# Softmax and gated linear attention layer followed by routed experts

A Trainium2 kernel in raw Bass, and a series of changes to it. Each change is traced through the code, then its result is given.

The kernel runs 16 groups (4 batches by 4 key-value heads) of 4 chunks of 128 tokens, with `u = C * g + c` numbering the chunks, and sends the tokens through 8 routed experts. PE, Scalar, Vector, Pool and SP each hold their own program, in which early and late groups are unrolled and, on Vector as printed, the middle ones run in a `Fori` loop. Semaphores are the order between engines; many, such as `s_kT`, `s_wta`, `s_o` and `s_gl`, are counted along the chunks. PSUM is divided into `S`, `PR`, `OA` and the single-bank `MS`, which holds gate sums, transposed keys, output sums and state sums in turn. Some SBUF buffers lie on the bytes of a released one, among them `wT_hi` on `wT`, and `wT_lo` on `stage`.

## The inputs

The reference program's inputs, by name, type and shape:

~~~text
L0_attn_hidden_states: float32 [4, 512, 256]
L0_attn_Wq: float32 [256, 2048]
L0_attn_Wk: float32 [256, 512]
L0_attn_Wv: float32 [256, 512]
L0_attn_Wo: float32 [2048, 256]
L0_ffn_gate_w: float32 [8, 256]
L0_ffn_w_gate: float32 [8, 256, 176]
L0_ffn_w_up: float32 [8, 256, 176]
L0_ffn_w_down: float32 [8, 176, 256]
~~~

## The kernel

This version passes the check below. Parts that the changes do not touch are left out, as marked.

~~~python
from contextlib import ExitStack
import concourse.bass as bass
from concourse import mybir
F32 = mybir.dt.float32
F32R = mybir.dt.float32r
I32 = mybir.dt.int32
BF16 = mybir.dt.bfloat16
ALU = mybir.AluOpType
ACT = mybir.ActivationFunctionType
AX_X = mybir.AxisListType.X
P128 = 128
B, N, HID = 4, 512, 256
H, KV, D = 16, 4, 128
GQ = H // KV
C = N // P128
NG = B * KV
NU = NG * C
KT2 = HID // P128
QKV = GQ * D + 2 * D
QK = GQ * D + D
GATE_NORM = 16.0
GCLAMP = 80.0 * GATE_NORM
EPS = 1e-5
E, F = 8, 176
TILES = B * N // P128
TPB = N // P128
PEEL = 7
ROUTE = NG - 8
SETS = ((0, 3 * TPB), (3 * TPB, TILES))
SLOT_TILES = [((b - a) * P128 * 2 + E * (P128 - 1)) // P128 for a, b in SETS]
NT_A, NT_B = SLOT_TILES
NT = NT_A + NT_B
MOST = [b - a for a, b in SETS]
GUW = KT2 * 2 * F
DNW = 2 * HID
TAIL = F - P128
NEG = -1.0e30
POOL_FROM = 1
HEAD = KV
WJOB = QKV
def later(eng, sem, value):
    if isinstance(value, int) and value <= 0:
        return
    eng.wait_ge(sem, value)
def tri(c):
    return c * (c + 1) // 2
def layer_kernel(nc, x_rows, x_cols, wqkv, wo_in, wgu, wdn, gate, rope_cos, rope_sin, cmat, cmask, slot_x, slot_y, out):
    with ExitStack() as ctx:
        def sb(name, shape, dt):
            return ctx.enter_context(nc.sbuf_tensor(name, shape, dt))
        def pb(name, shape):
            return ctx.enter_context(nc.psum_tensor(name, shape, F32))
        def sem(name):
            return ctx.enter_context(nc.semaphore(name))
        with nc.sbuf_tensor("w_hi", [P128, KV * KT2 * QKV], F32R) as w_hi, \
                nc.sbuf_tensor("w_lo", [P128, KV * KT2 * QKV], F32R) as w_lo:
            pass
        gu_w = sb("gu_w", [P128, E, GUW], F32)
        spare = sb("spare", [P128, KV * KT2 * QKV - E * GUW], F32)
        dn_w = sb("dn_w", [P128, E, DNW], F32)
        spare2 = sb("spare2", [P128, KV * KT2 * QKV - E * DNW], F32)
        wo_hi = sb("wo_hi", [P128, H * HID], F32R)
        wo_lo = sb("wo_lo", [P128, H * HID], F32R)
        with nc.sbuf_tensor("stage", [P128, 2, WJOB], F32) as stage:
            pass
        wT_lo = sb("wT_lo", [P128, C - 1, GQ * P128], F32R)
        acc = sb("acc", [P128, TILES, HID], F32)
        cos = sb("cos", [P128, C, D], F32)
        sin = sb("sin", [P128, C, D], F32)
        gate_w = sb("gate_w", [P128, KT2 * E], F32)
        cm = sb("cm", [P128, 3 * P128 + 2 + MOST[0] + NT_A + TILES * E], F32)
        ident = cm[:, 0:128]
# ... lines 73 to 95 left out
        rq_lo = sb("rq_lo", [P128, GQ * P128], F32R)
        KT_hi = sb("KT_hi", [P128, C * P128], F32R)
        KT_lo = sb("KT_lo", [P128, C * P128], F32R)
        qdT = sb("qdT", [P128, 2, GQ * P128], F32)
        kdT = sb("kdT", [P128, P128], F32)
        pr = sb("pr", [P128, GQ, N], F32)
        with nc.sbuf_tensor("wT", [P128, C, GQ * P128], F32) as wT:
            pass
        wT_hi = sb("wT_hi", [P128, C, GQ * P128], F32R)
        am = sb("am", [P128, GQ * P128], F32)
        oT_hi = sb("oT_hi", [P128, GQ * P128], F32R)
        oT_lo = sb("oT_lo", [P128, GQ * P128], F32R)
        V = sb("V", [P128, C, D], F32)
        V_hi = sb("V_hi", [P128, C - 1, D], F32R)
        V_lo = sb("V_lo", [P128, C - 1, D], F32R)
        U = sb("U", [P128, D], F32)
        Ut = sb("Ut", [P128, D], F32)
        Us = sb("Us", [P128, D], F32)
        eg = sb("eg", [P128, 2, 2 * P128 + 2], F32)
        gc = sb("gc", [P128, P128 + 2], F32)
        gl = sb("gl", [P128, D], F32)
        nabs = sb("nabs", [P128, D], F32)
        eabs = nabs
        lnp = nabs
        nmx = sb("nmx", [P128, GQ + 1], F32)
        se = sb("se", [P128, GQ + 1], F32)
        rse = sb("rse", [P128, 2, GQ + 1], F32)
        nm = sb("nm", [P128, GQ], F32)
        ls = sb("ls", [P128, GQ], F32)
        rl = sb("rl", [P128, GQ], F32)
# ... lines 126 to 170 left out
        S = pb("S", [P128, 4, 512])
        PR = pb("PR", [P128, 1024])
        OA = pb("OA", [P128, 512])
        MS = pb("MS", [P128, 512])
# ... lines 175 to 195 left out
        s_xg = [sem(f"s_xg{i}") for i in range(4)]
        s_tx, s_xT, s_gu, s_sg, s_h = (sem(n) for n in ("s_tx", "s_xT", "s_gu", "s_sg", "s_h"))
        s_th, s_hT, s_dn, s_yo, s_pad = (sem(n) for n in ("s_th", "s_hT", "s_dn", "s_yo", "s_pad"))
        s_y = [sem(f"s_y{i}") for i in range(3)]
        s_yg = [sem(f"s_yg{i}") for i in range(4)]
        s_us = sem("s_us")
        s_vhi, s_vlo, s_wtl = (sem(n) for n in ("s_vhi", "s_vlo", "s_wtl"))
        s_c0, s_cb, s_nmr, s_xo, s_out = (sem(n) for n in ("s_c0", "s_cb", "s_nmr", "s_xo", "s_out"))
        wv_hi = w_hi[:, :].rearrange("p (v n) -> p v n", v=KV)
        wv_lo = w_lo[:, :].rearrange("p (v n) -> p v n", v=KV)
        def proj_jobs(v):
            return [(wqkv[:, v, a:a + WJOB], wv_hi[:, v, a:a + WJOB], wv_lo[:, v, a:a + WJOB]) for a in (0, WJOB)]
        wo_jobs = [(wo_in[:, a:b], wo_hi[:, a:b], wo_lo[:, a:b]) for a, b in
                   ((a, min(a + WJOB, H * HID)) for a in range(H * HID // 2, H * HID, WJOB))]
        jobs = proj_jobs(1) + proj_jobs(2) + wo_jobs[0:2] + proj_jobs(3) + wo_jobs[2:]
        n_attn = len(jobs)
        def jobs_of(g, c):
            u = C * g + c
            return () if u == 1 else (0, 1) if u == 0 else (u,) if u < n_attn else ()
        PROJ_NEEDS = {0: 2, 1: 4, 2: 8}
        STATS_AT = {1: 0, 2: 1, 3: 2, 5: 3, 6: 4, 7: 5, 9: 6, 10: 7, 14: 8, 15: 9, 17: 10, 18: 11}
        TURN_AT = {k + 1: t for k, t in STATS_AT.items()}
        LOGITS_AT = {k + 2: t for k, t in STATS_AT.items()}
        COMPARE_AT = {("late", 9): 0, ("late", 13): 1, ("mid", 21): 2}
        RANK_AT = {("late", 10): 0, ("late", 14): 1, ("late", 21): 2}
        EXP_AT = {10: 0, 14: 1, 22: 2}
        COUNT_AT, PREFIX_AT, BASES_AT = ("mid", 22), 23, ("late", 23)
        SLOTS_AT = {("mid", 24): 0, ("mid", 25): 1}
        SEND_AT = {25: (0, 2), 26: (2, 4), 27: (4, 6), 28: (6, 8), 29: (8, 10), 30: (10, 12)}
        def route_step(g, c):
            return C * (g - ROUTE) + c if g >= ROUTE else None
        def job_stage(j):
            return stage[:, j % 2, 0:jobs[j][0].shape[1]]
        GU_IN = {18: (0, 2), 22: (2, 4), 26: (4, 6), 30: (6, 8)}
        DN_IN = {18: (0, 3), 22: (3, 6), 26: (6, 8)}
        def last_kv(e, width):
            return min((width * (e + 1) - 1) // (KT2 * QKV), KV - 1)
        def expert_cols(t, e, a, b):
            return t[:, bass.ds(e, 1), a:b].rearrange("p o n -> p (o n)")
        def slot_rows(t, q):
            if q < NT_A:
                return t[0][q * P128:(q + 1) * P128, :]
            return t[1][(q - NT_A) * P128:(q - NT_A + 1) * P128, :]
        def stored(q, s):
            return 16 * len([i for i in range(q) if i % 3 == s])
# ... lines 241 to 245 left out
        def x_tile(g, c):
            return ((g + c // C) // KV if isinstance(g, int) else HEAD // KV) * C + c % C
        def renews(g):
            return isinstance(g, int) and g < NG - 1 and (g + 1) % KV == 0
        def kv_of(g, c):
            g2 = g + c // C
            return g2 % KV
        def tile_of(g, c):
            return ((g + c // C) // KV) * C + c % C
        def acc_tile(g, c):
            t = tile_of(g, c)
            if isinstance(t, int):
                return acc[:, t, :]
            return acc[:, bass.ds(t, 1), :].rearrange("p o n -> p (o n)")
        def in_halves(g):
            return not (isinstance(g, int) and g < HEAD)
        def kv_count(g, c):
            return 3 * g + c + 1 if c >= 0 else 3 * g + min(c + 1, 0)
        block = ctx.enter_context(nc.Block())
        @block.sync
        def _(sp):
            def load_x(g, c):
# ... lines 268 to 271 left out
            def load_job(j):
                later(sp, s_jlo, j - 1)
                sp.dma_start(job_stage(j), jobs[j][0]).then_inc(s_job[j % 2], 16)
# ... lines 275 to 300 left out
            def clear_slots(s, a, b):
                sp.dma_start(slot_x[s].rearrange("(n p) d -> p n d", p=P128)[:, a:b, :],
                             zero[:, :].rearrange("p (o n) -> p o n", o=1).to_broadcast([P128, b - a, HID])).then_inc(s_zf, 16)
# ... lines 304 to 313 left out
            def store_slots(q):
                sp.wait_ge(s_yo, q + 1)
                sp.dma_start(slot_rows(slot_y, q), yo[:, q % 3, :]).then_inc(s_y[q % 3], 16)
# ... lines 317 to 344 left out
        def _(pe):
# ... lines 346 to 361 left out
                                         start=(i == 0), stop=(i == len(steps) - 1))
                last.then_inc(s_proj, 1)
            def gate_sums(g, c):
                u = C * g + c
                cc = c % C
                pe.wait_ge(s_gl, u + 1)
                later(pe, s_kT, 3 * u)
                if c - 2 < C - 1:
                    later(pe, s_kvr, 3 * g + c - 1)
                pe.matmul(MS[:, 0:128], gmat, gl[:, :], start=True, stop=True)
                pe.matmul(MS[:, 128:130], gl[:, :], halves, start=True, stop=True).then_inc(s_g, 1)
            def turn(g, c, has_next):
                u = C * g + c
# ... lines 375 to 387 left out
                pe.transpose(MS[:, 0:128], rp[:, par, 512:640], ident)
                pe.transpose(MS[:, 128:256], qd[:, par, 512:640], ident).then_inc(s_trk, 1)
            def score(g, c):
                u = C * g + c
                n = P128 * (c + 1)
                later(pe, s_wta, 6 * g + tri(c - 1) if c else 6 * g)
                later(pe, s_wtd, u)
                for h in range(GQ):
                    pe.matmul(S[:, h, n - 128:n], maskb[:, 0, :], maskb[:, 1, :], start=True, stop=False, skip_group_check=True)
                pe.wait_ge(s_rqT, u + 1)
                pe.wait_ge(s_kT, 3 * u + 3)
                if c:
                    pe.wait_ge(s_rql, 3 * g + c)
                whole, split = ((rqT, k0T),), ((rq_hi, KT_hi), (rq_hi, KT_lo), (rq_lo, KT_hi))
                for h in range(GQ):
                    steps = split if c else whole
                    for i, (q, k) in enumerate(steps):
                        last = pe.matmul(S[:, h, 0:n], q[:, h * 128:(h + 1) * 128], k[:, 0:n], start=False,
                                         stop=(i == len(steps) - 1), skip_group_check=True)
                    if h % 2:
                        last.then_inc(s_sc, 1)
            def gla_matrix(g, c):
                u = C * g + c
                later(pe, s_oTl, u)
                pe.wait_ge(s_qdT, u + 1)
                pe.matmul(OA[:, :], kdT[:, :], qdT[:, c % 2, :], start=True, stop=True).then_inc(s_at, 1)
            def output(g, c):
                u = C * g + c
                kv = kv_of(g, c)
                pe.wait_ge(s_oTl, u + 1)
                steps = [(h, o, w) for h in range(GQ) for o, w in ((oT_hi, wo_hi), (oT_hi, wo_lo), (oT_lo, wo_hi))]
                for i, (h, o, w) in enumerate(steps):
                    a = (kv * GQ + h) * HID
                    r = w[:, a:a + HID] if isinstance(a, int) else w[:, bass.ds(a, HID)]
                    last = pe.matmul(MS[:, 0:HID], o[:, h * 128:(h + 1) * 128], r, start=(i == 0), stop=(i == len(steps) - 1))
                last.then_inc(s_op, 1)
# ... lines 424 to 430 left out
            def gather(g, c, has_next, k=None):
                u = C * g + c
                pe.wait_ge(s_am, u + 1)
                if k in TURN_AT:
                    pe.wait_ge(s_xe, TURN_AT[k] + 1)
                if c:
                    pe.wait_ge(s_U, 3 * g + c)
                    pe.matmul(OA[:, :], U[:, :], qdT[:, c % 2, :], start=True, stop=False)
                pe.wait_ge(s_v, u + 1)
                if c and in_halves(g):
                    pe.wait_ge(s_vlo, 3 * g + c - 3 * HEAD)
                for j in range(c):
                    pe.wait_ge(s_wta, 6 * g + tri(c - 1) + j + 1)
                    if in_halves(g):
                        pe.matmul(OA[:, :], V_hi[:, j, :], wT_hi[:, j, :], start=False, stop=False)
                        pe.matmul(OA[:, :], V_lo[:, j, :], wT_hi[:, j, :], start=False, stop=False)
                        pe.wait_ge(s_wtl, 6 * g + tri(c - 1) + j + 1 - 6 * HEAD)
                        pe.matmul(OA[:, :], V_hi[:, j, :], wT_lo[:, j, :], start=False, stop=False)
                    else:
                        pe.matmul(OA[:, :], V[:, j, :], wT[:, j, :], start=False, stop=False)
                pe.wait_ge(s_wtd, u + 1)
                last = pe.matmul(OA[:, :], V[:, c, :], wT[:, c, :], start=(c == 0), stop=True)
                last.then_inc(s_o, 1)
                if c < C - 1:
                    pe.wait_ge(s_kT, 3 * (u + 2))
                    pe.matmul(MS[:, 384:512], qd[:, c % 2, 512:640], V[:, c, :], start=True, stop=True).then_inc(s_kv, 1)
            def turn_tokens(a, b, to):
                pe.wait_ge(s_x1a, b)
                for i in range(b - a):
                    for k in range(KT2):
                        last = pe.transpose(to[:, (KT2 * i + k) * 128:(KT2 * i + k + 1) * 128],
                                            acc[:, a + i, k * 128:(k + 1) * 128], ident)
                last.then_inc(s_xt, 1)
# ... lines 464 to 469 left out
            def prefix(s, to):
# ... lines 471 to 475 left out
                pe.matmul(to[:, b - a:b - a + E], ones[:, :], run[:, a:b].rearrange("p (e t) -> p e t", e=E)[:, :, m - 1],
                          start=True, stop=True).then_inc(s_pf, 1)
            def step(g, c, first=False, last=False, k=None):
                n1, n2 = not (last and c >= 3), not (last and c >= 2)
                score(g, c)
                if c:
                    gla_matrix(g, c)
                if n1 and c != 1:
                    gate_sums(g, c + 1)
                if n2:
                    if c == 2 and isinstance(g, int) and g < HEAD:
                        pe.wait_ge(s_jlo, PROJ_NEEDS.get(g, n_attn))
                    if c == 0:
                        project(g, c + 2, lambda: gla_matrix(g, c), at=2)
                    elif c == 1:
                        project(g, c + 2, lambda: gate_sums(g, c + 1), at=4)
                    else:
                        project(g, c + 2)
                if n1:
                    pe.wait_ge(s_gc, C * g + c + 2)
                else:
                    pe.wait_ge(s_kvr, 3 * NG)
                if k in LOGITS_AT:
                    pe.wait_ge(s_gate, 16)
                    pe.wait_ge(s_xe, LOGITS_AT[k] + 1)
                    logits(x1T[:, LOGITS_AT[k] % 2 * 256:], 1, MS[:, 256:384])
                if k == PREFIX_AT:
                    prefix(0, MS[:, 256:384])
                if not (first and c == 0):
                    output(g - 1 if c == 0 else g, C - 1 if c == 0 else c - 1)
                if not n1:
                    turn_x(0)
                    turn_x(1)
                turn_weights(g, c)
                if k in TURN_AT:
                    pe.wait_ge(s_am, C * g + c + 1)
                    turn_tokens(TURN_AT[k], TURN_AT[k] + 1, OA)
                if n1:
                    turn(g, c + 1, n2)
                gather(g, c, n1, k)
            def xside(q):
                return PR[:, (q % 2) * 512:(q % 2) * 512 + 256]
# ... lines 518 to 600 left out
        def _(act):
            def o_out(g, c):
                u = C * g + c
                act.wait_ge(s_o, u + 1)
                later(act, s_op, u)
                nc.scalar.copy(oT_hi[:, :], OA[:, :]).then_inc(s_oT, 1)
            def job_high(j):
                act.wait_ge(s_job[j % 2], 16 * (j // 2 + 1))
                nc.scalar.copy(jobs[j][1], job_stage(j)).then_inc(s_jhi, 1)
# ... lines 610 to 633 left out
            def copy_out(g, c):
                u = C * g + c
                act.wait_ge(s_proj, u + 1)
                later(act, s_v, u - 3)
                nc.scalar.copy(qkv[:, c % C, :], PR[:, 0:QKV]).then_inc(s_cp, 1)
            def features(g, c):
                u = C * g + c
                par = c % 2
                act.wait_ge(s_mx, u + 1)
                later(act, s_qd, 2 * (u - 1))
                later(act, s_re, u)
                for h in range(GQ + 1):
                    last = nc.scalar.activation(eqk[:, par, h * 128:(h + 1) * 128], qkv[:, c % C, h * 128:(h + 1) * 128],
                                                ACT.Exp, bias=nmx[:, h:h + 1], scale=1.0, accum_out=se[:, h:h + 1])
                last.then_inc(s_eq, 1)
            def gate_logs(g, c):
                u = C * g + c
                act.wait_ge(s_cp, u + 1)
                later(act, s_gl, u)
                nc.scalar.activation(nabs[:, :], qkv[:, c % C, 512:640], ACT.Abs).then_inc(s_na, 1)
                act.wait_ge(s_na, u + 1)
                nc.scalar.activation(eabs[:, :], nabs[:, :], ACT.Exp, scale=-1.0).then_inc(s_ea, 1)
                act.wait_ge(s_ea, u + 1)
                nc.scalar.activation(lnp[:, :], eabs[:, :], ACT.Ln, bias=1.0).then_inc(s_ln, 1)
            def weights_out(g, c):
                u = C * g + c
                later(act, s_o, u)
                for j in range(c):
                    act.wait_ge(s_pt, 10 * g + tri(c) + j + 1)
                    nc.scalar.copy(wT_hi[:, j, :] if in_halves(g) else wT[:, j, :], S[:, j, :]).then_inc(s_wta, 1)
            def q_out(g, c):
                u = C * g + c
                act.wait_ge(s_trq, u + 1)
                later(act, s_sc, 2 * u)
                nc.scalar.copy(rq_hi[:, :] if c % C else rqT[:, :], PR[:, 0:512]).then_inc(s_rqT, 1)
            def qd_out(g, c):
                u = C * g + c
                act.wait_ge(s_trd, u + 1)
                later(act, s_o, u - 1)
                nc.scalar.copy(qdT[:, c % 2, :], PR[:, 512:1024]).then_inc(s_qdT, 1)
            def step(g, c, first=False, last=False, k=None):
                n1, n2 = not (last and c >= 3), not (last and c >= 2)
                if c != 1 and not (first and c == 0):
                    o_out(g - 1 if c == 0 else g, C - 1 if c == 0 else c - 1)
                if c:
                    carry_state(g, c)
                if k in EXP_AT:
                    router_exp(EXP_AT[k])
                if isinstance(g, int):
                    for j in jobs_of(g, c):
                        job_high(j)
                exps(g, c)
                if n1:
                    exp_gates(g, c + 1)
                if n2:
                    copy_out(g, c + 2)
                if not n1:
                    x_out(0)
                    x_out(1)
                if first and c:
                    act.wait_ge(s_splo, 3 if c == 1 else 4)
                weights_out(g, c)
                if k in TURN_AT:
                    tokens_out(TURN_AT[k], x1T[:, TURN_AT[k] % 2 * 256:(TURN_AT[k] % 2 + 1) * 256], OA[:, 0:256])
                if n1:
                    q_out(g, c + 1)
                    qd_out(g, c + 1)
                if c == 0:
                    gate_logs(g, c + 2)
                    o_out(g, c)
                if n2:
                    features(g, c + 2)
                if n2 and c:
                    gate_logs(g, c + 2)
            def tokens_out(p, to, src):
                act.wait_ge(s_xt, p + 1)
                nc.scalar.copy(to, src).then_inc(s_xe, 1)
            def router_exp(n):
                act.wait_ge(s_lx, n + 1)
                nc.scalar.activation(pe_[:, TPB * n:TPB * (n + 1), :], lx[:, :, :], ACT.Exp).then_inc(s_pe, 1)
            def x_out(q):
                act.wait_ge(s_tx, q + 1)
                nc.scalar.copy(xT[:, q % 2, :], PR[:, (q % 2) * 512:(q % 2) * 512 + 256]).then_inc(s_xT, 1)
            def silu(q):
                act.wait_ge(s_gu, q + 1)
                nc.scalar.activation(sg[:, q % 2, :], S[:, q % 2, 0:F], ACT.Silu).then_inc(s_sg, 1)
            def h_out(q):
                act.wait_ge(s_th, q + 1)
                nc.scalar.copy(hT[:, q % 2, :], S[:, 2 + q % 2, 0:256]).then_inc(s_hT, 1)
            def y_out(q):
                act.wait_ge(s_dn, q + 1)
                later(act, s_y[q % 3], 16 * (q // 3))
                nc.scalar.copy(yo[:, q % 3, :], OA[:, 0:HID]).then_inc(s_yo, 1)
            def norm2(n, i):
                a = acc[:, TPB * n + i, :]
                act.wait_ge(s_nmr, 2 * n + i // 2 + 1)
                nc.scalar.activation(a, a, ACT.Identity, bias=nmr[:, i:i + 1], scale=rstd[2][:, i:i + 1]).then_inc(s_xo, 1)
            def wo_high(i):
                a = slice(i * 1024, (i + 1) * 1024)
                nc.scalar.copy(wo_hi[:, a], wTf[:, a]).then_inc(s_sphi, 1)
            act.preload_act_table_set("natural_log_exp_and_others")
            for i in range(KT2):
                act.wait_ge(s_w0[i], 16)
                nc.scalar.copy(w_hi[:, i * QKV:(i + 1) * QKV], prf[:, i * QKV:(i + 1) * QKV]).then_inc(s_sphi, 1)
            copy_out(0, 0)
            features(0, 0)
            gate_logs(0, 0)
            copy_out(0, 1)
            exp_gates(0, 0)
            q_out(0, 0)
            features(0, 1)
            qd_out(0, 0)
            gate_logs(0, 1)
            act.wait_ge(s_wor, 16)
            wo_high(0)
            for c in range(C):
                step(0, c, first=True)
                if c == 0:
                    wo_high(1)
# ... lines 753 to 785 left out
        def _(dve):
            def exp_view(t):
                return t.rearrange("p (h d) -> p h d", d=128)
            def o_low(g, c):
                dve.wait_ge(s_oT, C * g + c + 1)
                nc.vector.tensor_tensor(oT_lo[:, :], OA[:, :], oT_hi[:, :].bitcast(F32), ALU.subtract).then_inc(s_oTl, 1)
# ... lines 792 to 816 left out
            def normalise(g, c, pair):
# ... lines 818 to 824 left out
                nc.vector.tensor_tensor(pr[:, h, 0:n], S[:, h, 0:n], rl[:, h].rearrange("p (h o) -> p h o", o=1)
                                        .to_broadcast([P128, 2, n]), ALU.mult).then_inc(s_pn, 1)
            def clamp_gates(g, c):
                u = C * g + c
                w = P128 + 2
                dve.wait_ge(s_g, u + 1)
                later(dve, s_eg, 2 * u)
                nc.vector.tensor_scalar(gc[:, 0:w], MS[:, 0:w], -GCLAMP, GCLAMP, ALU.max, ALU.min).then_inc(s_gc, 1)
            def decay(g, c):
                u = C * g + c
                par = c % 2
                dve.wait_ge(s_eg, 2 * (u + 1))
                dve.wait_ge(s_re, u + 1)
                later(dve, s_trk, u - 1)
                if (c - 2) % C < C - 1:
                    later(dve, s_kv, kv_count(g, c - 2))
                for h in range(GQ + 1):
                    e = eg[:, par, 0:128] if h < GQ else eg[:, par, 130:258]
                    done = nc.vector.scalar_tensor_tensor(out=qd[:, par, h * 128:(h + 1) * 128],
                                                          in0=eqk[:, par, h * 128:(h + 1) * 128],
                                                          scalar=rse[:, par, h:h + 1], in1=e, op0=ALU.mult, op1=ALU.mult)
                    if h >= GQ - 1:
                        done.then_inc(s_qd, 1)
            def add_output(g, c):
# ... lines 849 to 851 left out
                nc.vector.scalar_tensor_tensor(out=a, in0=MS[:, 0:HID], scalar=0.5, in1=a, op0=ALU.mult,
                                               op1=ALU.add).then_inc(s_acc, 1)
            def prepare(g, c):
                u = C * g + c
                x = qkv[:, c % C, 0:QK]
                dve.wait_ge(s_cp, u + 1)
                later(dve, s_eq, u)
                nc.vector.tensor_reduce(nmx[:, :], exp_view(x), AX_X, ALU.max, negate=True).then_inc(s_mx, 1)
            def weights_low(g, c):
                u = C * g + c
                later(dve, s_o, u)
                for j in range(c):
                    dve.wait_ge(s_wta, 6 * g + tri(c - 1) + j + 1)
                    nc.vector.tensor_tensor(wT_lo[:, j, :], S[:, j, :], wT_hi[:, j, :].bitcast(F32), ALU.subtract).then_inc(s_wtl, 1)
            def add_gla(g, c):
                u = C * g + c
                dve.wait_ge(s_pt, 10 * g + tri(c) + c + 1)
                dve.wait_ge(s_am, u + 1)
                later(dve, s_o, u)
                nc.vector.tensor_tensor(wT[:, c, :], S[:, c, :], am[:, :], ALU.add).then_inc(s_wtd, 1)
            def wo_low(i):
                dve.wait_ge(s_sphi, i + 3)
                a = slice(i * 1024, (i + 1) * 1024)
                nc.vector.tensor_tensor(wo_lo[:, a], wTf[:, a], wo_hi[:, a].bitcast(F32), ALU.subtract).then_inc(s_splo, 1)
            def k_out(g, c):
                u = C * g + c
                dve.wait_ge(s_trk, u + 1)
                later(dve, s_sc, 2 * u)
                later(dve, s_at, u)
                a = slice((c % C) * 128, (c % C + 1) * 128)
                if c % C == 0:
                    nc.vector.tensor_copy(k0T[:, :], MS[:, 0:128])
                nc.vector.tensor_copy(KT_hi[:, a], MS[:, 0:128]).then_inc(s_kT, 1)
                nc.vector.tensor_copy(kdT[:, :], MS[:, 128:256]).then_inc(s_kT, 1)
                dve.wait_ge(s_kT, 3 * u + 1)
                nc.vector.tensor_tensor(KT_lo[:, a], MS[:, 0:128], KT_hi[:, a].bitcast(F32), ALU.subtract).then_inc(s_kT, 1)
            def q_low(g, c):
                u = C * g + c
                if c % C:
                    dve.wait_ge(s_rqT, u + 1)
                    nc.vector.tensor_tensor(rq_lo[:, :], PR[:, 0:512], rq_hi[:, :].bitcast(F32), ALU.subtract).then_inc(s_rql, 1)
            def feature_sums(g, c):
                u = C * g + c
# ... lines 895 to 898 left out
            def gate_out(g, c):
# ... lines 900 to 902 left out
                nc.vector.scalar_tensor_tensor(out=gl[:, :], in0=qkv[:, c % C, 512:640], scalar=0.0, in1=lnp[:, :],
                                               op0=ALU.min, op1=ALU.subtract).then_inc(s_gl, 1)
            routed = [0]
            def link(ins):
# ... lines 907 to 909 left out
            def norm_stats(which, t):
                nc.vector.bn_stats(st[which][:, t % TPB, :], acc[:, t, :]).then_inc(s_bn[which], 1)
            def moments(t):
# ... lines 913 to 916 left out
                dve.wait_ge(s_bn[1], 2 * t + 2)
                nc.vector.tensor_scalar(ve[1][:, t % TPB:t % TPB + 1], mv[1][:, t % TPB, 1:2], EPS, None, ALU.add).then_inc(s_ve[1], 1)
            def logits_in(a, b, src, count):
                dve.wait_ge(s_lgm, count)
                nc.vector.tensor_copy(lg[:, a:b, :].rearrange("p a e -> p (a e)"), src).then_inc(s_lgc, 1)
            def of_set(t, s):
                a, b = SETS[s][0] * E, SETS[s][1] * E
                return t[:, a:b].rearrange("p (e t) -> p t e", e=E)
# ... lines 925 to 1009 left out
            def step(g, c, first=False, last=False, k=None):
                n1, n2 = not (last and c >= 3), not (last and c >= 2)
                if c > 1:
                    o_low(g, c - 1)
                if c:
                    update_state(g, c)
                score_max(g, c, 0)
                if c == 0 and not first:
                    o_low(g - 1, C - 1)
                score_max(g, c, 1)
                if c == 1:
                    feature_sums(g, c + 1)
                if c:
                    mask_gla(g, c)
                if n1 and c == 1:
                    clamp_gates(g, c + 1)
                normalise(g, c, 0)
                if n1 and c != 1:
                    clamp_gates(g, c + 1)
                normalise(g, c, 1)
                if c == 0:
                    mask_gla(g, c)
                if k is not None:
                    beside("mid", k)
                if k in LOGITS_AT or k == PREFIX_AT:
                    dve.wait_ge(s_op, C * g + c)
                if k in LOGITS_AT:
                    t = LOGITS_AT[k]
                    logits_in(t, t + 1, MS[:, 256:256 + E], t + 1)
                if k == PREFIX_AT:
                    prefix_in(0, MS[:, 256:384])
                if first and c == 0:
                    wo_low(0)
                else:
                    add_output(g - 1 if c == 0 else g, C - 1 if c == 0 else c - 1)
                if n2 and c:
                    prepare(g, c + 2)
                if first and c in (0, 2):
                    dve.wait_ge(s_splo, 4 if c else 3)
                if in_halves(g):
                    weights_low(g, c)
                add_gla(g, c)
                if n1:
                    k_out(g, c + 1)
                    q_low(g, c + 1)
                if c == 0:
                    prepare(g, c + 2)
                    o_low(g, c)
                    gate_out(g, c + 2)
                if k is not None:
                    beside("late", k)
                if n2 and c:
                    feature_sums(g, c + 2)
                    gate_out(g, c + 2)
                if first and c == 1:
                    wo_low(1)
# ... lines 1066 to 1078 left out
            def multiply(q):
                dve.wait_ge(s_sg, q + 1)
                nc.vector.tensor_tensor(hbuf[:, q % 2, 0:F], sg[:, q % 2, :], S[:, q % 2, F:2 * F], ALU.mult).then_inc(s_h, 1)
            def combine(t):
                a = acc[:, t, :]
# ... lines 1084 to 1087 left out
                nc.vector.scalar_tensor_tensor(out=a, in0=yg[:, t % 4, 1, :], scalar=wts[:, 1, t:t + 1], in1=a, op0=ALU.mult,
                                               op1=ALU.add).then_inc(s_cb, 1)
                dve.wait_ge(s_cb, t + 1)
                norm_stats(2, t)
            def moments2(n, h):
# ... lines 1093 to 1097 left out
                dve.wait_ge(s_bn[2], 2 * TPB * n + 4 * h + 4)
                nc.vector.tensor_scalar(ve[2][:, i], mv[2][:, i, 1], EPS, None, ALU.add).then_inc(s_ve[2], 1)
            def shift2(n, h):
                i = slice(2 * h, 2 * h + 2)
                dve.wait_ge(s_rs[2], 2 * n + h + 1)
                nc.vector.scalar_tensor_tensor(out=nmr[:, i], in0=mv[2][:, i, 0], scalar=-1.0, in1=rstd[2][:, i],
                                               op0=ALU.mult, op1=ALU.mult).then_inc(s_nmr, 1)
            for i in range(KT2):
                dve.wait_ge(s_sphi, i + 1)
                a = slice(i * QKV, (i + 1) * QKV)
                nc.vector.tensor_tensor(w_lo[:, a], prf[:, a], w_hi[:, a].bitcast(F32), ALU.subtract).then_inc(s_splo, 1)
            dve.wait_ge(s_cst, 64)
            prepare(0, 0)
# ... lines 1111 to 1115 left out
            k_out(0, 0)
            feature_sums(0, 1)
            gate_out(0, 1)
            dve.wait_ge(s_xin, 16)
            for c in range(C):
                step(0, c, first=True)
            for g in range(1, HEAD):
                for c in range(C):
                    step(g, c)
            with dve.Fori(HEAD, PEEL) as g:
                for c in range(C):
                    step(g, c)
            dve.wait_ge(s_tab, 2)
            for g in range(PEEL, NG):
                for c in range(C):
                    step(g, c, last=g == NG - 1, k=route_step(g, c))
            o_low(NG - 1, C - 1)
            dve.wait_ge(s_trk, NU)
            nc.vector.memset(hbuf[:, :, F:2 * P128], 0.0).then_inc(s_pad, 1)
            multiply(0)
# ... lines 1136 to 1181 left out
        def _(pool):
            def rotate(g, c):
                u = C * g + c
                x4 = qkv[:, c % C, 0:QK].rearrange("p (h w d) -> p h w d", w=2, d=64)
                pool.wait_ge(s_cp, u + 1)
                later(pool, s_rp, u)
                later(pool, s_trk, u - 1)
                for t, src, to in ((cos, x4, rp[:, c % 2, :]), (sin, x4[:, :, ::-1, :], rt[:, :])):
                    tab = t[:, c % C, :].rearrange("p (o w d) -> p o w d", o=1, w=2).to_broadcast([P128, GQ + 1, 2, 64])
                    nc.gpsimd.tensor_tensor(to.rearrange("p (h w d) -> p h w d", w=2, d=64), src, tab,
                                            ALU.mult).then_inc(s_rt, 1)
                pool.wait_ge(s_rt, 2 * (u + 1))
                nc.gpsimd.tensor_tensor(rp[:, c % 2, :], rp[:, c % 2, :], rt[:, :], ALU.add).then_inc(s_rp, 1)
            def weigh_features(g, c):
                u = C * g + c
                par = c % 2
                pool.wait_ge(s_re, u + 1)
                e = eqk[:, par, :].rearrange("p (h d) -> p h d", d=128)
                nc.gpsimd.tensor_tensor(e, e, rse[:, par, :].rearrange("p (h o) -> p h o", o=1)
                                        .to_broadcast([P128, GQ + 1, 128]), ALU.mult).then_inc(s_wf, 1)
            def decay(g, c):
                u = C * g + c
                par = c % 2
                pool.wait_ge(s_wf, u + 1 - POOL_FROM)
                pool.wait_ge(s_eg, 2 * (u + 1))
                later(pool, s_trk, u - 1)
                if (c - 2) % C < C - 1:
                    later(pool, s_kv, kv_count(g, c - 2))
                nc.gpsimd.tensor_tensor(qd[:, par, 0:512].rearrange("p (h d) -> p h d", d=128),
                                        eqk[:, par, 0:512].rearrange("p (h d) -> p h d", d=128),
                                        eg[:, par, 0:128].rearrange("p (o d) -> p o d", o=1).to_broadcast([P128, GQ, 128]),
                                        ALU.mult).then_inc(s_qd, 1)
                nc.gpsimd.tensor_tensor(qd[:, par, 512:640], eqk[:, par, 512:640], eg[:, par, 130:258],
                                        ALU.mult).then_inc(s_qd, 1)
            def move_v(g, c):
                nc.gpsimd.tensor_copy(V[:, c, :], qkv[:, c, 640:768]).then_inc(s_v, 1)
            def split_v(g, c):
                n = 3 * g + c + 1 - 3 * HEAD
                nc.gpsimd.tensor_scalar(V_hi[:, c, :], qkv[:, c, 640:768], 1.0, 0.0, ALU.mult, ALU.add).then_inc(s_vhi, 1)
                pool.wait_ge(s_vhi, n)
                nc.gpsimd.tensor_tensor(V_lo[:, c, :], qkv[:, c, 640:768], V_hi[:, c, :].bitcast(F32), ALU.subtract).then_inc(s_vlo, 1)
            def x_wait(g, c):
                b = x_tile(g, c) // C
                pool.wait_ge(s_xr[c % 2], 16 * (2 * b + c % C // 2 + 1))
                later(pool, s_proj, C * (KV * b - 1) + c % C + 1)
            def x_split(g, c):
                u = C * g + c
                hi, lo, raw = xs_hi[:, c % C, :, :], xs_lo[:, c % C, :, :], xraw[:, c % 2, :, :]
                nc.gpsimd.tensor_scalar(hi, raw, 1.0, 0.0, ALU.mult, ALU.add).then_inc(s_xhs, 1)
                pool.wait_ge(s_xhs, x_tile(g, c) + 1)
                nc.gpsimd.tensor_tensor(lo, raw, hi.bitcast(F32), ALU.subtract).then_inc(s_xls, 1)
            def split(j):
                hi, lo = jobs[j][1:]
                pool.wait_ge(s_jhi, j + 1)
                nc.gpsimd.tensor_tensor(lo, job_stage(j), hi.bitcast(F32), ALU.subtract).then_inc(s_jlo, 1)
            def step(g, c, first=False, last=False, k=None):
                pool.wait_ge(s_cp, C * g + c + 1)
                later(pool, s_o, C * g + c)
                if not (last and c == 3):
                    weigh_features(g, c + 1)
                move_v(g, c)
                if not (last and c == 3):
                    decay(g, c + 1)
                if in_halves(g) and c < C - 1:
                    split_v(g, c)
                if not (last and c >= 2):
                    rotate(g, c + 2)
                if renews(g):
                    x_wait(g, c + 4)
                    x_split(g, c + 4)
                if isinstance(g, int):
                    for j in jobs_of(g, c):
                        split(j)
                if k in STATS_AT:
                    norm1(STATS_AT[k])
                if k in SEND_AT:
                    for t in range(*SEND_AT[k]):
                        send(t)
            def norm1(t):
                i = slice(t % TPB, t % TPB + 1)
                pool.wait_ge(s_ve[1], t + 1)
                nc.gpsimd.tensor_tensor(rstd[1][:, i], ve[1][:, i], neghalf[:, i], ALU.pow).then_inc(s_rs[1], 1)
                pool.wait_ge(s_rs[1], t + 1)
                nc.gpsimd.tensor_scalar(acc[:, t, :], acc[:, t, :], mv[1][:, t % TPB, 0:1], rstd[1][:, i],
                                        ALU.subtract, ALU.mult).then_inc(s_x1a, 1)
            def send(t):
                s = 0 if t < SETS[0][1] else 1
                if t == SETS[s][0]:
                    pool.wait_ge(s_sl, s + 1)
                    pool.wait_ge(s_zf, 64)
                    pool.wait_ge(s_x1a, SETS[s][1])
                for r in range(2):
                    nc.gpsimd.indirect_dma_start(slot_x[s], bass.IndirectOffsetOnAxis(ap=sloti[:, r, t:t + 1], axis=0),
                                                 acc[:, t, :], None).then_inc(s_sent[s], 16)
            def fetch(t):
                if t == 0 or t == SETS[1][0]:
                    for i in range(3):
                        pool.wait_ge(s_y[i], stored(NT_A if t == 0 else NT, i))
                later(pool, s_cb, t - 3)
                for r in range(2):
# ... lines 1282 to 1328 left out
def kernel(L0_attn_hidden_states, L0_attn_Wq, L0_attn_Wk, L0_attn_Wv, L0_attn_Wo, L0_ffn_gate_w, L0_ffn_w_gate,
# ... lines 1330 to 1334 left out
    def by_kv(w, heads):
        return w.reshape(KT2, P128, KV, heads * D).transpose(1, 2, 0, 3)
# ... lines 1337 to 1339 left out
    def per_expert(w):
        return np.asarray(w).reshape(E, KT2, P128, F)
# ... lines 1342 to 1356 left out
    starts = np.concatenate([np.tile(np.arange(m) > 0, E) for m in MOST])
# ... lines 1358 to 1366 left out
    for name, a in named.items():
        a = np.ascontiguousarray(a)
        arrays["in_" + name] = a
        aps[name] = nc.dram_tensor("in_" + name, a.shape, mybir.dt.from_np(a.dtype), kind="ExternalInput").ap()
    out = nc.dram_tensor("out_0", (B, N, HID), F32, kind="ExternalOutput").ap()
    slot_x = [nc.dram_tensor(f"slot_x{i}", (n * P128, HID), F32).ap() for i, n in enumerate(SLOT_TILES)]
    slot_y = [nc.dram_tensor(f"slot_y{i}", (n * P128, HID), F32).ap() for i, n in enumerate(SLOT_TILES)]
# ... lines 1374 to 1377 left out
~~~

## The check

Each version is built for the chip and then run in the instruction-level simulator with its race detector on. The run must end, and the outputs must be finite and agree with the reference within bounds. A version can fail by a data race (a PSUM bank conflict among them), a semaphore race, a deadlock, NaN or inf, wrong values, a read of memory that it has not written, or a refusal by the build. The simulator fills memory that was never written with NaN and refuses most reads of bytes that still belong to an earlier tile.

## Change 1, to the kernel above

~~~diff
--- before.py
+++ after.py
@@ -200,6 +200,7 @@
         s_yg = [sem(f"s_yg{i}") for i in range(4)]
         s_us = sem("s_us")
         s_vhi, s_vlo, s_wtl = (sem(n) for n in ("s_vhi", "s_vlo", "s_wtl"))
+        s_kd = sem("s_kd")
         s_c0, s_cb, s_nmr, s_xo, s_out = (sem(n) for n in ("s_c0", "s_cb", "s_nmr", "s_xo", "s_out"))
         wv_hi = w_hi[:, :].rearrange("p (v n) -> p v n", v=KV)
         wv_lo = w_lo[:, :].rearrange("p (v n) -> p v n", v=KV)
@@ -365,7 +366,8 @@
                 u = C * g + c
                 cc = c % C
                 pe.wait_ge(s_gl, u + 1)
-                later(pe, s_kT, 3 * u)
+                later(pe, s_kT, 2 * u)
+                later(pe, s_kd, u)
                 if c - 2 < C - 1:
                     later(pe, s_kvr, 3 * g + c - 1)
                 pe.matmul(MS[:, 0:128], gmat, gl[:, :], start=True, stop=True)
@@ -395,7 +397,7 @@
                 for h in range(GQ):
                     pe.matmul(S[:, h, n - 128:n], maskb[:, 0, :], maskb[:, 1, :], start=True, stop=False, skip_group_check=True)
                 pe.wait_ge(s_rqT, u + 1)
-                pe.wait_ge(s_kT, 3 * u + 3)
+                pe.wait_ge(s_kT, 2 * u + 2)
                 if c:
                     pe.wait_ge(s_rql, 3 * g + c)
                 whole, split = ((rqT, k0T),), ((rq_hi, KT_hi), (rq_hi, KT_lo), (rq_lo, KT_hi))
@@ -410,6 +412,7 @@
                 u = C * g + c
                 later(pe, s_oTl, u)
                 pe.wait_ge(s_qdT, u + 1)
+                pe.wait_ge(s_kd, u + 1)
                 pe.matmul(OA[:, :], kdT[:, :], qdT[:, c % 2, :], start=True, stop=True).then_inc(s_at, 1)
             def output(g, c):
                 u = C * g + c
@@ -452,7 +455,8 @@
                 last = pe.matmul(OA[:, :], V[:, c, :], wT[:, c, :], start=(c == 0), stop=True)
                 last.then_inc(s_o, 1)
                 if c < C - 1:
-                    pe.wait_ge(s_kT, 3 * (u + 2))
+                    pe.wait_ge(s_kT, 2 * (u + 2))
+                    pe.wait_ge(s_kd, u + 2)
                     pe.matmul(MS[:, 384:512], qd[:, c % 2, 512:640], V[:, c, :], start=True, stop=True).then_inc(s_kv, 1)
             def turn_tokens(a, b, to):
                 pe.wait_ge(s_x1a, b)
@@ -671,6 +675,11 @@
                 act.wait_ge(s_trd, u + 1)
                 later(act, s_o, u - 1)
                 nc.scalar.copy(qdT[:, c % 2, :], PR[:, 512:1024]).then_inc(s_qdT, 1)
+            def kd_out(g, c):
+                u = C * g + c
+                act.wait_ge(s_trk, u + 1)
+                later(act, s_at, u)
+                nc.scalar.copy(kdT[:, :], MS[:, 128:256]).then_inc(s_kd, 1)
             def step(g, c, first=False, last=False, k=None):
                 n1, n2 = not (last and c >= 3), not (last and c >= 2)
                 if c != 1 and not (first and c == 0):
@@ -698,6 +707,7 @@
                 if n1:
                     q_out(g, c + 1)
                     qd_out(g, c + 1)
+                    kd_out(g, c + 1)
                 if c == 0:
                     gate_logs(g, c + 2)
                     o_out(g, c)
@@ -743,6 +753,7 @@
             q_out(0, 0)
             features(0, 1)
             qd_out(0, 0)
+            kd_out(0, 0)
             gate_logs(0, 1)
             act.wait_ge(s_wor, 16)
             wo_high(0)
@@ -877,13 +888,11 @@
                 u = C * g + c
                 dve.wait_ge(s_trk, u + 1)
                 later(dve, s_sc, 2 * u)
-                later(dve, s_at, u)
                 a = slice((c % C) * 128, (c % C + 1) * 128)
                 if c % C == 0:
                     nc.vector.tensor_copy(k0T[:, :], MS[:, 0:128])
                 nc.vector.tensor_copy(KT_hi[:, a], MS[:, 0:128]).then_inc(s_kT, 1)
-                nc.vector.tensor_copy(kdT[:, :], MS[:, 128:256]).then_inc(s_kT, 1)
-                dve.wait_ge(s_kT, 3 * u + 1)
+                dve.wait_ge(s_kT, 2 * u + 1)
                 nc.vector.tensor_tensor(KT_lo[:, a], MS[:, 0:128], KT_hi[:, a].bitcast(F32), ALU.subtract).then_inc(s_kT, 1)
             def q_low(g, c):
                 u = C * g + c
~~~

The copy of `MS[:, 128:256]` into `kdT` moves from `k_out` on the Vector engine to a new `kd_out` on the Scalar engine, counted by `s_kd`, and `s_kT` now counts two per chunk. Two things are to be checked: whether every reader of `kdT` and every rewrite of `MS[:, 128:256]` is ordered by `s_kd`, and whether `kd_out` runs once per chunk without a circular wait.

`gla_matrix` is the printed reader of `kdT`; it waits `s_kd` at `u + 1`, and `kd_out` overwrites `kdT` only after `later(act, s_at, u)`. `gate_sums` rewrites columns from 128 after `s_kd` at `u`, when the previous chunk has been copied, and `output` and `turn` stand behind it on PE; in the last step, which has no `gate_sums`, `output` stands behind `gla_matrix`. The first place holds.

`kd_out(0, 0)` stands in the prologue and `kd_out(g, c + 1)` in `step` under `n1`, one per chunk. It needs `s_trk` and `s_at`, raised by `turn` and `gla_matrix`, which PE issues before the `gather` that awaits `s_kd`. There is no circle.

The fault is a third matter. `MS` is 512 F32 columns, 2048 bytes, one PSUM bank. For chunk 0, `k_out(0, 0)` and `kd_out(0, 0)` both start on `s_trk` at 1 alone, because `later` drops zero counts. Vector's copy of `MS[:, 0:128]` into `KT_hi` and Scalar's copy of `MS[:, 128:256]` are then unordered. The Trainium skill's PSUM page says two engines reading one bank and quadrant collide, disjoint columns included.

Verdict: it fails with a data race.

Result: the version failed with a data race.

~~~text
PsumBankConflict: PSUM bank conflict (core 0): Activation READ(MS) and the earlier DVE READ(MS) both use PSUM bank 7, partitions 0-31, and nothing orders them: the earlier instruction is DVE instruction #14 and engine Activation is only synchronized with DVE instructions through #12. Two engines may not access one 2048-byte PSUM bank within the same 32-partition quadrant at the same time, reads included and whether or not their bytes overlap (here partitions 0-127 on DVE and 0-127 on Activation): the bank is one single-ported RAM per partition and the hardware does not arbitrate. On trn2 the NEFF runs to completion and NRT reports TRAINIUM_NC_ERROR_TYPE_PSUM_COLLISION (NRT_EXEC_COMPLETED_WITH_ERR, code 1004), a colliding read can return corrupted data and a colliding Activation or DVE write is mostly dropped; measured for every pairing of a PE write, an Activation read or write and a DVE read or write in one block, clean across quadrants and across banks. Order the two with a semaphore wait, or put them on different banks. (neuron-cc's scheduler fences such pairs, in a pass concourse does not run; Tile serializes the accesses to each PSUM bank.)
[cut]
~~~

## Change 2, to the kernel above

This one passes the check and is taken as given; a later change starts from it.

~~~diff
--- before.py
+++ after.py
@@ -106,8 +106,6 @@
         oT_hi = sb("oT_hi", [P128, GQ * P128], F32R)
         oT_lo = sb("oT_lo", [P128, GQ * P128], F32R)
         V = sb("V", [P128, C, D], F32)
-        V_hi = sb("V_hi", [P128, C - 1, D], F32R)
-        V_lo = sb("V_lo", [P128, C - 1, D], F32R)
         U = sb("U", [P128, D], F32)
         Ut = sb("Ut", [P128, D], F32)
         Us = sb("Us", [P128, D], F32)
@@ -115,8 +113,8 @@
         gc = sb("gc", [P128, P128 + 2], F32)
         gl = sb("gl", [P128, D], F32)
         nabs = sb("nabs", [P128, D], F32)
-        eabs = nabs
-        lnp = nabs
+        eabs = sb("eabs", [P128, D], F32)
+        lnp = sb("lnp", [P128, D], F32)
         nmx = sb("nmx", [P128, GQ + 1], F32)
         se = sb("se", [P128, GQ + 1], F32)
         rse = sb("rse", [P128, 2, GQ + 1], F32)
@@ -199,7 +197,6 @@
         s_y = [sem(f"s_y{i}") for i in range(3)]
         s_yg = [sem(f"s_yg{i}") for i in range(4)]
         s_us = sem("s_us")
-        s_vhi, s_vlo, s_wtl = (sem(n) for n in ("s_vhi", "s_vlo", "s_wtl"))
         s_c0, s_cb, s_nmr, s_xo, s_out = (sem(n) for n in ("s_c0", "s_cb", "s_nmr", "s_xo", "s_out"))
         wv_hi = w_hi[:, :].rearrange("p (v n) -> p v n", v=KV)
         wv_lo = w_lo[:, :].rearrange("p (v n) -> p v n", v=KV)
@@ -257,8 +254,6 @@
             if isinstance(t, int):
                 return acc[:, t, :]
             return acc[:, bass.ds(t, 1), :].rearrange("p o n -> p (o n)")
-        def in_halves(g):
-            return not (isinstance(g, int) and g < HEAD)
         def kv_count(g, c):
             return 3 * g + c + 1 if c >= 0 else 3 * g + min(c + 1, 0)
         block = ctx.enter_context(nc.Block())
@@ -437,19 +432,12 @@
                     pe.wait_ge(s_U, 3 * g + c)
                     pe.matmul(OA[:, :], U[:, :], qdT[:, c % 2, :], start=True, stop=False)
                 pe.wait_ge(s_v, u + 1)
-                if c and in_halves(g):
-                    pe.wait_ge(s_vlo, 3 * g + c - 3 * HEAD)
-                for j in range(c):
-                    pe.wait_ge(s_wta, 6 * g + tri(c - 1) + j + 1)
-                    if in_halves(g):
-                        pe.matmul(OA[:, :], V_hi[:, j, :], wT_hi[:, j, :], start=False, stop=False)
-                        pe.matmul(OA[:, :], V_lo[:, j, :], wT_hi[:, j, :], start=False, stop=False)
-                        pe.wait_ge(s_wtl, 6 * g + tri(c - 1) + j + 1 - 6 * HEAD)
-                        pe.matmul(OA[:, :], V_hi[:, j, :], wT_lo[:, j, :], start=False, stop=False)
+                for j in range(c + 1):
+                    if j < c:
+                        pe.wait_ge(s_wta, 6 * g + tri(c - 1) + j + 1)
                     else:
-                        pe.matmul(OA[:, :], V[:, j, :], wT[:, j, :], start=False, stop=False)
-                pe.wait_ge(s_wtd, u + 1)
-                last = pe.matmul(OA[:, :], V[:, c, :], wT[:, c, :], start=(c == 0), stop=True)
+                        pe.wait_ge(s_wtd, u + 1)
+                    last = pe.matmul(OA[:, :], V[:, j, :], wT[:, j, :], start=(c == 0 and j == 0), stop=(j == c))
                 last.then_inc(s_o, 1)
                 if c < C - 1:
                     pe.wait_ge(s_kT, 3 * (u + 2))
@@ -649,18 +637,18 @@
             def gate_logs(g, c):
                 u = C * g + c
                 act.wait_ge(s_cp, u + 1)
-                later(act, s_gl, u)
                 nc.scalar.activation(nabs[:, :], qkv[:, c % C, 512:640], ACT.Abs).then_inc(s_na, 1)
                 act.wait_ge(s_na, u + 1)
                 nc.scalar.activation(eabs[:, :], nabs[:, :], ACT.Exp, scale=-1.0).then_inc(s_ea, 1)
                 act.wait_ge(s_ea, u + 1)
+                later(act, s_gl, u)
                 nc.scalar.activation(lnp[:, :], eabs[:, :], ACT.Ln, bias=1.0).then_inc(s_ln, 1)
             def weights_out(g, c):
                 u = C * g + c
                 later(act, s_o, u)
                 for j in range(c):
                     act.wait_ge(s_pt, 10 * g + tri(c) + j + 1)
-                    nc.scalar.copy(wT_hi[:, j, :] if in_halves(g) else wT[:, j, :], S[:, j, :]).then_inc(s_wta, 1)
+                    nc.scalar.copy(wT[:, j, :], S[:, j, :]).then_inc(s_wta, 1)
             def q_out(g, c):
                 u = C * g + c
                 act.wait_ge(s_trq, u + 1)
@@ -857,12 +845,6 @@
                 dve.wait_ge(s_cp, u + 1)
                 later(dve, s_eq, u)
                 nc.vector.tensor_reduce(nmx[:, :], exp_view(x), AX_X, ALU.max, negate=True).then_inc(s_mx, 1)
-            def weights_low(g, c):
-                u = C * g + c
-                later(dve, s_o, u)
-                for j in range(c):
-                    dve.wait_ge(s_wta, 6 * g + tri(c - 1) + j + 1)
-                    nc.vector.tensor_tensor(wT_lo[:, j, :], S[:, j, :], wT_hi[:, j, :].bitcast(F32), ALU.subtract).then_inc(s_wtl, 1)
             def add_gla(g, c):
                 u = C * g + c
                 dve.wait_ge(s_pt, 10 * g + tri(c) + c + 1)
@@ -1046,8 +1028,6 @@
                     prepare(g, c + 2)
                 if first and c in (0, 2):
                     dve.wait_ge(s_splo, 4 if c else 3)
-                if in_halves(g):
-                    weights_low(g, c)
                 add_gla(g, c)
                 if n1:
                     k_out(g, c + 1)
@@ -1119,10 +1099,7 @@
             dve.wait_ge(s_xin, 16)
             for c in range(C):
                 step(0, c, first=True)
-            for g in range(1, HEAD):
-                for c in range(C):
-                    step(g, c)
-            with dve.Fori(HEAD, PEEL) as g:
+            with dve.Fori(1, PEEL) as g:
                 for c in range(C):
                     step(g, c)
             dve.wait_ge(s_tab, 2)
@@ -1215,11 +1192,6 @@
                                         ALU.mult).then_inc(s_qd, 1)
             def move_v(g, c):
                 nc.gpsimd.tensor_copy(V[:, c, :], qkv[:, c, 640:768]).then_inc(s_v, 1)
-            def split_v(g, c):
-                n = 3 * g + c + 1 - 3 * HEAD
-                nc.gpsimd.tensor_scalar(V_hi[:, c, :], qkv[:, c, 640:768], 1.0, 0.0, ALU.mult, ALU.add).then_inc(s_vhi, 1)
-                pool.wait_ge(s_vhi, n)
-                nc.gpsimd.tensor_tensor(V_lo[:, c, :], qkv[:, c, 640:768], V_hi[:, c, :].bitcast(F32), ALU.subtract).then_inc(s_vlo, 1)
             def x_wait(g, c):
                 b = x_tile(g, c) // C
                 pool.wait_ge(s_xr[c % 2], 16 * (2 * b + c % C // 2 + 1))
@@ -1242,8 +1214,6 @@
                 move_v(g, c)
                 if not (last and c == 3):
                     decay(g, c + 1)
-                if in_halves(g) and c < C - 1:
-                    split_v(g, c)
                 if not (last and c >= 2):
                     rotate(g, c + 2)
                 if renews(g):
~~~

## Change 3, on top of change 2

This one passes the check and is taken as given; some later changes start from it.

~~~diff
--- before.py
+++ after.py
@@ -99,9 +99,7 @@
         qdT = sb("qdT", [P128, 2, GQ * P128], F32)
         kdT = sb("kdT", [P128, P128], F32)
         pr = sb("pr", [P128, GQ, N], F32)
-        with nc.sbuf_tensor("wT", [P128, C, GQ * P128], F32) as wT:
-            pass
-        wT_hi = sb("wT_hi", [P128, C, GQ * P128], F32R)
+        wT = sb("wT", [P128, C, GQ * P128], F32)
         am = sb("am", [P128, GQ * P128], F32)
         oT_hi = sb("oT_hi", [P128, GQ * P128], F32R)
         oT_lo = sb("oT_lo", [P128, GQ * P128], F32R)
~~~

## Change 4, to the kernel above

~~~diff
--- before.py
+++ after.py
@@ -1046,8 +1046,6 @@
                     prepare(g, c + 2)
                 if first and c in (0, 2):
                     dve.wait_ge(s_splo, 4 if c else 3)
-                if in_halves(g):
-                    weights_low(g, c)
                 add_gla(g, c)
                 if n1:
                     k_out(g, c + 1)
@@ -1119,10 +1117,7 @@
             dve.wait_ge(s_xin, 16)
             for c in range(C):
                 step(0, c, first=True)
-            for g in range(1, HEAD):
-                for c in range(C):
-                    step(g, c)
-            with dve.Fori(HEAD, PEEL) as g:
+            with dve.Fori(1, PEEL) as g:
                 for c in range(C):
                     step(g, c)
             dve.wait_ge(s_tab, 2)
~~~

The change removes the call of `weights_low` from the Vector engine's step and runs groups 1 to `PEEL - 1` in one `Fori` loop there. Two things are to be checked: whether every Vector wait and address in `step` is right when `g` is a loop register from 1, and whether `s_wtl` and `wT_lo` are still supplied for each use in `gather`.

`dve.Fori(1, PEEL)` runs groups 1 to 6 with `g` a register. The printed counts are linear in it (`u = C * g + c`, `10 * g`), `later` issues the wait for a value that is not an integer, and `acc_tile` addresses with `bass.ds(t, 1)`. The question `in_halves(g)`, which tells integers from registers, leaves the Vector step with its call. The first place holds.

In the printed code `then_inc(s_wtl, 1)` and the write of `wT_lo` stand only in `weights_low`, whose one call is removed. `gather` still takes the split branch from group `HEAD` = 4. Chunk (4, 0) has no `j`. Chunk (4, 1) is `u` = 17, and for `j` = 0 PE waits `s_wtl` at 24 + 0 + 0 + 1 - 24 = 1, while the count is 0.

PE thus never raises `s_o` from 17 to 18. Scalar's `o_out(4, 1)` waits `s_o` at 18, so `s_oT` stays 17; Vector's `o_low(4, 1)` waits `s_oT` at 18; Pool's next step waits `s_o` at 18. None of them holds an increment of `s_wtl`. The unwritten `wT_lo` lies behind the same wait and is never read.

Verdict: it deadlocks.

Result: the version deadlocked.

~~~text
DeadlockException: Deadlock detected!
simulate(): machine quiescent with 12 timeline(s) still parked — deadlock:
  The program has branches, so an instruction said to be still to come may never run.
  Core 0: PE is stuck at I-2207 (Matmult, kernel.py:448): s_wtl (Sem208) is 0 and must be >= 1. Nothing found on this core adds to it.
  Core 0: DVE is stuck at I-11708 (TensorTensor, kernel.py:791): s_oT (Sem154) is 17 and must be >= 18. ACT I-9027 (TensorCopy, kernel.py:606) adds 1 on each pass of its loop, and ACT is stuck in that loop at I-9142; 40 more instructions would add to it.
  Core 0: SP is stuck at I-97 (DMACopy, kernel.py:270): s_xls (Sem115) is 8 and must be >= 9. PL I-14733 (TensorTensor, kernel.py:1227) would add 1, but comes 45 instructions after I-14656, where PL is stuck; 7 more instructions would add to it.
[cut]
~~~

## Change 5, on top of change 3

~~~diff
--- before.py
+++ after.py
@@ -61,9 +61,7 @@
         spare2 = sb("spare2", [P128, KV * KT2 * QKV - E * DNW], F32)
         wo_hi = sb("wo_hi", [P128, H * HID], F32R)
         wo_lo = sb("wo_lo", [P128, H * HID], F32R)
-        with nc.sbuf_tensor("stage", [P128, 2, WJOB], F32) as stage:
-            pass
-        wT_lo = sb("wT_lo", [P128, C - 1, GQ * P128], F32R)
+        stage = sb("stage", [P128, 2, WJOB], F32)
         acc = sb("acc", [P128, TILES, HID], F32)
         cos = sb("cos", [P128, C, D], F32)
         sin = sb("sin", [P128, C, D], F32)
@@ -195,6 +193,8 @@
         s_y = [sem(f"s_y{i}") for i in range(3)]
         s_yg = [sem(f"s_yg{i}") for i in range(4)]
         s_us = sem("s_us")
+        s_vhi, s_vlo, s_wtl = (sem(n) for n in ("s_vhi", "s_vlo", "s_wtl"))
+        s_kd = sem("s_kd")
         s_c0, s_cb, s_nmr, s_xo, s_out = (sem(n) for n in ("s_c0", "s_cb", "s_nmr", "s_xo", "s_out"))
         wv_hi = w_hi[:, :].rearrange("p (v n) -> p v n", v=KV)
         wv_lo = w_lo[:, :].rearrange("p (v n) -> p v n", v=KV)
@@ -252,6 +252,8 @@
             if isinstance(t, int):
                 return acc[:, t, :]
             return acc[:, bass.ds(t, 1), :].rearrange("p o n -> p (o n)")
+        def in_halves(g):
+            return not (isinstance(g, int) and g < HEAD)
         def kv_count(g, c):
             return 3 * g + c + 1 if c >= 0 else 3 * g + min(c + 1, 0)
         block = ctx.enter_context(nc.Block())
@@ -358,7 +360,8 @@
                 u = C * g + c
                 cc = c % C
                 pe.wait_ge(s_gl, u + 1)
-                later(pe, s_kT, 3 * u)
+                later(pe, s_kT, 2 * u)
+                later(pe, s_kd, u)
                 if c - 2 < C - 1:
                     later(pe, s_kvr, 3 * g + c - 1)
                 pe.matmul(MS[:, 0:128], gmat, gl[:, :], start=True, stop=True)
~~~

The change allocates `stage` in place of `wT_lo`, declares four semaphores and `in_halves`, and makes `gate_sums` wait for `s_kT` at `2 * u` and `s_kd` at `u`. Two things are to be checked: whether the `s_kT` wait covers all reads of `MS` by `k_out`, and whether some instruction raises `s_kd` to each awaited count.

`k_out` is unchanged and raises `s_kT` three times per chunk: for `KT_hi`, for `kdT` and for `KT_lo`, all read from `MS`. The new wait at `2 * u` is weaker than three per chunk. In `step`, however, `score(g, c)` stands before `gate_sums(g, c + 1)` on PE and waits `s_kT` at `3 * u + 3`, which is all three copies of chunk `u`. PE passes that wait first, so the rewrite of `MS` is still behind every read.

`s_kd` is declared by this diff, so no unchanged line can name it, and the diff's only use is `later(pe, s_kd, u)`. No instruction increments it. For `gate_sums(0, 0)` the count is 0 and `later` returns at once. In the first `step`, `gate_sums(0, 1)` has `u` = 1 and waits for 1 while the semaphore holds 0.

PE stops there, before the matmul that raises `s_g` a second time. Vector's `clamp_gates(0, 1)` waits `s_g` at 2 and cannot raise `s_gc`, which PE's own step awaits at 2 further on. `stage` and the unused declarations play no part.

Verdict: it deadlocks.

Result: the version deadlocked.

~~~text
DeadlockException: Deadlock detected!
simulate(): machine quiescent with 18 timeline(s) still parked — deadlock:
  The program has branches, so an instruction said to be still to come may never run.
  Core 0: PE is stuck at I-402 (Matmult, kernel.py:367): s_kd (Sem209) is 0 and must be >= 1. Nothing found on this core adds to it.
  Core 0: PL is stuck at I-14097 (TensorTensor, kernel.py:1188): s_eg (Sem129) is 2 and must be >= 4. ACT I-8132 (Activation, kernel.py:621) would add 1, but ACT is stuck at it; 109 more instructions would add to it.
  Core 0: DVE is stuck at I-11161 (EventSemaphore, just before kernel.py:821): s_g (Sem127) is 1 and must be >= 2. PE I-403 (Matmult, kernel.py:368) would add 1, but comes 1 instruction after I-
~~~

## Change 6, on top of change 3

~~~diff
--- before.py
+++ after.py
@@ -61,9 +61,7 @@
         spare2 = sb("spare2", [P128, KV * KT2 * QKV - E * DNW], F32)
         wo_hi = sb("wo_hi", [P128, H * HID], F32R)
         wo_lo = sb("wo_lo", [P128, H * HID], F32R)
-        with nc.sbuf_tensor("stage", [P128, 2, WJOB], F32) as stage:
-            pass
-        wT_lo = sb("wT_lo", [P128, C - 1, GQ * P128], F32R)
+        stage = sb("stage", [P128, 2, WJOB], F32)
         acc = sb("acc", [P128, TILES, HID], F32)
         cos = sb("cos", [P128, C, D], F32)
         sin = sb("sin", [P128, C, D], F32)
@@ -111,8 +109,8 @@
         gc = sb("gc", [P128, P128 + 2], F32)
         gl = sb("gl", [P128, D], F32)
         nabs = sb("nabs", [P128, D], F32)
-        eabs = sb("eabs", [P128, D], F32)
-        lnp = sb("lnp", [P128, D], F32)
+        eabs = nabs
+        lnp = nabs
         nmx = sb("nmx", [P128, GQ + 1], F32)
         se = sb("se", [P128, GQ + 1], F32)
         rse = sb("rse", [P128, 2, GQ + 1], F32)
@@ -195,6 +193,7 @@
         s_y = [sem(f"s_y{i}") for i in range(3)]
         s_yg = [sem(f"s_yg{i}") for i in range(4)]
         s_us = sem("s_us")
+        s_vhi, s_vlo, s_wtl = (sem(n) for n in ("s_vhi", "s_vlo", "s_wtl"))
         s_c0, s_cb, s_nmr, s_xo, s_out = (sem(n) for n in ("s_c0", "s_cb", "s_nmr", "s_xo", "s_out"))
         wv_hi = w_hi[:, :].rearrange("p (v n) -> p v n", v=KV)
         wv_lo = w_lo[:, :].rearrange("p (v n) -> p v n", v=KV)
~~~

The change allocates `stage` in place of `wT_lo`, makes `eabs` and `lnp` names for `nabs` again, and declares `s_vhi`, `s_vlo` and `s_wtl`. Two things are to be checked: whether `stage` keeps bytes of its own with no use of `wT_lo` left, and whether `gate_out` has read `lnp` before `gate_logs` next writes those bytes.

`stage` takes 2 * 768 * 4 = 6144 bytes a partition, exactly `wT_lo`'s 3 * 512 * 4, so the buffers up to `nabs` do not move; those behind it move down by the 1024 bytes of the two dropped buffers. The version it starts from has no `weights_low` and no split branch in `gather`, the users of `wT_lo`. `load_job(j)` waits `s_jlo` at `j - 1`, after `split(j - 2)` has read the same half.

With one buffer, `gate_out` of chunk `u - 1` must read `lnp` before `Abs` of chunk `u`. The printed `s_gl` wait stands only before `Ln`. At `c` = 0, `gate_logs(g, 2)` waits `s_cp`, hence `s_proj`; PE issues that `project` behind `gate_sums(g, 1)`, which waits `s_gl` at `u`. For `c` from 1, `features` comes first and waits `s_mx`; Vector reaches that `prepare` after `clamp_gates` of chunk `u - 1`, whose `s_g` follows the same `s_gl` wait.

In the prologue, `gate_logs(0, 1)` follows `qd_out(0, 0)`; `decay` feeds `qd` of chunk 0 after `s_eg` at 2, from gates clamped out of sums of `gl`, and `gate_sums(0, 0)` waits `s_gl` at 1. `s_na` and `s_ea` order the in-place steps.

Verdict: it passes the check.

Result: the version passed the check.

## Change 7, to the kernel above

~~~diff
--- before.py
+++ after.py
@@ -654,13 +654,14 @@
                 act.wait_ge(s_na, u + 1)
                 nc.scalar.activation(eabs[:, :], nabs[:, :], ACT.Exp, scale=-1.0).then_inc(s_ea, 1)
                 act.wait_ge(s_ea, u + 1)
+                later(act, s_gl, u)
                 nc.scalar.activation(lnp[:, :], eabs[:, :], ACT.Ln, bias=1.0).then_inc(s_ln, 1)
             def weights_out(g, c):
                 u = C * g + c
                 later(act, s_o, u)
                 for j in range(c):
                     act.wait_ge(s_pt, 10 * g + tri(c) + j + 1)
-                    nc.scalar.copy(wT_hi[:, j, :] if in_halves(g) else wT[:, j, :], S[:, j, :]).then_inc(s_wta, 1)
+                    nc.scalar.copy(wT[:, j, :], S[:, j, :]).then_inc(s_wta, 1)
             def q_out(g, c):
                 u = C * g + c
                 act.wait_ge(s_trq, u + 1)
~~~

The change adds a second `s_gl` wait in `gate_logs`, before the `Ln`, and makes `weights_out` write `wT` in every group. Two things are to be checked: whether the added wait is always met by a `gate_out` that does not depend on it, and whether `wT_hi` holds properly written F32R values when `gather` and `weights_low` read it.

`gate_logs` already has `later(act, s_gl, u)` before its `Abs`. The added wait names the same semaphore and the same count, so it is met whenever Scalar reaches it. The count `u` comes from `gate_out` of the chunks before `u`, which read earlier `lnp` values and need nothing from this `Ln`. The first place holds.

`wT` is released by its `with` block, and `wT_hi`, of the same 8192 bytes, is laid on it. `weights_out` held the only printed write of `wT_hi`; it now writes `wT[:, j, :]` in every group. From group 4, `in_halves(g)` is true: `gather` reads `wT_hi[:, j, :]`, and so does `weights_low`. At chunk (4, 1), `weights_out` raises `s_wta` from 24 to 25, both readers wait for 24 + 0 + 0 + 1 = 25, and both then read `wT_hi[:, 0, :]`.

Those bytes were last written as `wT`, the earlier tile, and no printed instruction writes `wT_hi`. The check refuses such a read. The split is lost as well: `weights_low` would subtract an exact F32 copy from `S` and leave a remainder of zero, but the refused read comes first.

Verdict: it reads memory that it has not written, or goes out of bounds.

Result: the version read memory that it had not written, or went out of bounds.

~~~text
RuntimeError: Attempt to read data for sbuf tensor wT_hi (id: 44) accessed memory that's potentially conflicting with
  - wT (line 102, 
~~~
